# A change to a kernel

A Trainium2 kernel in raw Bass. Each change is traced through the code before it is run; then its result is given, and at the end why.

## The inputs

From the reference program:

~~~python
kernel_name = 'mk_flamingo_gated_d1_seqx_r4_e6a9f2'
~~~

The reference program's inputs, by name, type and shape:

~~~text
x: float32 [4, 512, 256]
ctx_1024: float32 [4, 1024, 256]
g_xattn: float32 [1]
g_ffn: float32 [1]
L0_xattn_cos: float32 [1024, 32]
L0_xattn_sin: float32 [1024, 32]
L0_xattn_ln_lat_g: float32 [256]
L0_xattn_ln_lat_b: float32 [256]
L0_xattn_ln_ctx_g: float32 [256]
L0_xattn_ln_ctx_b: float32 [256]
L0_xattn_Wq: float32 [256, 1024]
L0_xattn_Wkv: float32 [256, 2048]
L0_xattn_Wo: float32 [1024, 256]
L0_xattn_bo: float32 [256]
L0_ffn_w1: float32 [4, 256, 1024]
L0_ffn_b1: float32 [4, 1024]
L0_ffn_w2: float32 [4, 1024, 256]
L0_ffn_b2: float32 [4, 256]
L0_ffn_wr: float32 [256, 4]
L0_ffn_br: float32 [4]
~~~

## The kernel

This version passes the check below. Parts that the changes do not touch are left out, as marked.

~~~python
from contextlib import ExitStack
import concourse.bass as bass
from concourse import mybir
ALU = mybir.AluOpType
ACT = mybir.ActivationFunctionType
F32 = mybir.dt.float32
F32R = mybir.dt.float32r
EPS = 1e-5
CLIP = 11.0
EXP_LOW, EXP_HIGH = 1.6701700790245659e-05, 59874.14171519782
def flamingo_kernel(nc, x, ctx_in, g_xattn, g_ffn, cos, sin, lat_g, lat_b, ctx_g, ctx_b, w_q, w_kv, w_o, b_o,
                    w_1, b_1, w_2, b_2, w_r, b_r, out):
    P = 128
    B, N, D = x.shape
    S = ctx_in.shape[1]
    INNER = w_q.shape[1]
    HALF = cos.shape[1]
    DH = 2 * HALF
    E, _, HID = w_1.shape
    KT = D // P
    UNITS = INNER // (4 * DH)
    UW = 4 * DH
    ST = S // P
    NT = N // P
# ... lines 25 to 28 left out
    MT = HID // P
    EARLY = (B - 1) * NT
    TS = 256
    TOKENS = B * N
    JOBS = (2 * TOKENS) // TS + E - 1
    FULL = (2 * EARLY * P) // TS - E + 1
    OPEN = FULL + E
# ... lines 36 to 41 stand in the diff
            return stack.enter_context(nc.sbuf_tensor(name, [P] + shape, dt))
        def ps(name, width):
            return stack.enter_context(nc.psum_tensor(name, [P, width], F32))
        def sem(name):
            return stack.enter_context(nc.semaphore(name))
        w2all = sb("w2all", [E * 2 * MT * D], F32R)
# ... lines 48 to 51 left out
        lat_t = acts[:, 4 * S:4 * S + 4 * N].rearrange("p (l k n) -> p l k n", l=2, k=KT)
        o_sp = acts[:, 4 * S + 4 * N:].rearrange("p (l q n) -> p l q n", l=2, q=2)
        x_k = acts[:, 4 * S:4 * S + 4 * N].rearrange("p (t l k n) -> p t l k n", t=2, l=2, k=KT)
        q_hid = sb("q_hid", [8 * N], F32R)
        q_sp = q_hid[:, 0:4 * N].rearrange("p (r l n) -> p r l n", r=2, l=2)
        hid_sp = q_hid[:, 0:4 * N].rearrange("p (r l n) -> p r l n", r=4, l=2)
# ... lines 58 to 62 left out
        pall = prob[:].rearrange("p a h n -> p (a h n)")
        wkv_raw = pall.rearrange("p (u k w n) -> p u k w n", u=4, k=KT, w=2)
        acc = sb("acc", [2, 2 * N])
        xacc = sb("xacc", [B * NT, D])
# ... lines 67 to 70 left out
        rows = sb("rows", [4, REC])
        more = sb("more", [4, REC])
# ... lines 73 to 94 left out
        sel = sb("sel", [4, 2, 2])
        target = sb("target", [4, 2], mybir.dt.int32)
        r_keep = sb("r_keep", [48])
# ... lines 98 to 131 left out
        f_neg = f_stats[:, 40:40 + 2 * NT]
        f_mv = f_stats[:, 96:128].rearrange("p (t c) -> p t c", c=2)
        f_rs = f_stats[:, 128:160].rearrange("p (a t) -> p a t", a=2)
# ... lines 135 to 140 stand in the diff
        temp = lat_r[:].rearrange("p t d -> p (t d)")
        blank = temp[:, 760:760 + REC]
        r_counts = temp[:, 0:96]
# ... lines 144 to 165 left out
        y_all = [lat_r[:], acc[:, 0, :].rearrange("p (t d) -> p t d", t=NT), more[:, :, 0:D]]
# ... lines 167 to 170 left out
        mi = ps("mi", N)
        hb = [kv[:], sc[0][:, 0:N], sc[0][:, N:2 * N], pv[:]]
        yb = [sc[1][:, 0:N], sc[1][:, N:2 * N]]
        xs_d = nc.dram_tensor("slots_x", [JOBS * TS, REC], F32)
        ys_d = nc.dram_tensor("tokens_y", [2 * TOKENS, D], F32)
# ... lines 176 to 186 left out
        const2 = sem("const2")
# ... lines 188 to 239 left out
        slots_clear = sem("slots_clear")
# ... lines 241 to 249 left out
        s_tr = sem("s_tr")
        s_high = sem("s_high")
        s_ready = sem("s_ready")
# ... lines 253 to 259 stand in the diff
        cs_out = sem("cs_out")
        y_took = sem("y_took")
        z_took = sem("z_took")
        ld_b2 = sem("ld_b2")
        ld_c = [sem("ld_c0"), sem("ld_c1")]
# ... lines 265 to 270 stand in the diff
        f_ldw = [sem("f_ldw0"), sem("f_ldw1")]
        f_stat = sem("f_stat")
        f_agg = sem("f_agg")
# ... lines 274 to 287 left out
        w_low = sem("w_low")
# ... lines 289 to 293 left out
        h_mm = sem("h_mm")
# ... lines 295 to 298 left out
        y_mm = sem("y_mm")
        fin = sem("fin")
# ... lines 301 to 309 left out
        QH = N // 2
# ... lines 311 to 314 left out
        def wait(eng, semaphore, count):
            if count > 0:
                eng.wait_ge(semaphore, count)
# ... lines 318 to 333 left out
        def piece_raw(piece):
            i = RAW_OF[piece]
            spare = more[:].rearrange("p t d -> p (t d)")[:, 0:1024]
# ... lines 337 to 339 left out
        def piece_of(piece, part):
            if piece < KT:
                return w1_of(0, piece, part)
            at = (piece - KT) * 2048 + part * 1024
            return w2all[:, at:at + 1024]
        def hidden_bank(n):
            return sc[1][:, N:2 * N] if n in (3, 7) else hb[n % 4]
        def w1_of(job, k, part):
            if job % 2 == 0:
                return acts[:, (part * KT + k) * 1024:(part * KT + k + 1) * 1024]
            if part == 0:
                return q_hid[:, 4 * N + k * 1024:4 * N + (k + 1) * 1024]
            return (wq[:].rearrange("p l k n -> p (l k n)"), acts[:, 4 * S + 4 * N:4 * S + 4 * N + 1024])[k]
        def w2_of(e, m, part):
            return w2all[:, bass.ds(e * 4096 + (m // 4 * 2 + part) * 1024 + m % 4 * D, D)]
# ... lines 355 to 366 left out
        def raw_of(job, k):
            if job == 1:
                return wraw[:, k * 1024:(k + 1) * 1024]
            at = (job % 2 * KT + k) * 1024
# ... lines 371 to 393 left out
        def _(sp):
            def bcast(v):
                return v.rearrange("(a n) -> a n", a=1).to_broadcast([P, v.shape[0]])
            def load_ctx(b, t):
                wait(sp, c_tr, tile_no(b, t) - 3)
# ... lines 399 to 405 left out
            def load_wo(b, u, last):
# ... lines 407 to 410 left out
                for g in range(4):
                    half, h = g // 2, g % 2
                    at = h * DH + half * 32
                    sp.dma_start(w_raw[g * 32:(g + 1) * 32], w_o[u * UW:(u + 1) * UW, :].rearrange("(q p) n -> p q n", p=P)
                                 [at:at + 32]).then_inc(ld_wo, 16)
# ... lines 416 to 419 left out
            def before():
# ... lines 421 to 427 left out
                sp.dma_start(xacc[:, 0:NT, :], x[0].rearrange("(a p) d -> p a d", p=P)).then_inc(ld_x[0], 16)
# ... lines 429 to 441 left out
                for t in range(1, B):
                    sp.dma_start(xacc[:, t * NT:(t + 1) * NT, :], x[t].rearrange("(a p) d -> p a d", p=P)).then_inc(ld_x[1], 16)
            def step(b, u, s, last):
# ... lines 445 to 452 left out
                    load_ctx(b + 1, i - LOAD)
                if last and i == STEPS:
# ... lines 455 to 460 stand in the diff
                if last and u == UNITS - 1:
                    for piece in LOADS_AT[s]:
                        load_piece(piece, expert[0])
# ... lines 464 to 467 left out
            expert = [None]
            def load_piece(piece, e):
# ... lines 470 to 483 left out
                else:
                    src = w_2[(piece - KT) // 2].rearrange("(h m p) n -> h p m n", h=2, p=P)[(piece - KT) % 2]
                    sp.dma_start(piece_raw(piece).rearrange("p (m n) -> p m n", n=D), src).then_inc(ld_p[i], 16)
            def load_slots(k):
# ... lines 488 to 492 left out
                wait(sp, s_tr, k - 1)
                wait(sp, chosen, k - 1)
                sp.dma_start(x_slots[:, k % 2], xs_d[k * TS:(k + 1) * TS, :].rearrange("(i p) d -> p i d", p=P)
                             ).then_inc(ld_slot[k % 2], 16)
            def load_weights(job):
# ... lines 498 to 504 left out
                else:
                    sp.wait_ge(w_low, job - 2)
                at = job % 2 * KT * 1024
# ... lines 508 to 510 left out
            def load_constant(n):
                if n == 0:
                    sp.wait_ge(p_low, PIECES)
                wait(sp, c_took, 2 * (n - 1))
# ... lines 515 to 517 left out
            def load_tokens(n):
                b, r = n // 2, n % 2
                if n == 0:
                    sp.wait_ge(cs_mm, 1)
                    sp.wait_ge(y_done[0], 32 * ((DONE + 1) // 2))
                    sp.wait_ge(y_done[1], 32 * (DONE // 2))
# ... lines 524 to 535 stand in the diff
            sp.dma_start(b2_rows, b_2[:]).then_inc(ld_b2, 16)
            load_constant(0)
            load_constant(1)
# ... lines 539 to 543 left out
                if 6 <= k < 13:
                    load_constant(2 * (k - 5))
                    load_constant(2 * (k - 5) + 1)
# ... lines 547 to 558 stand in the diff
        def _(pool):
            g = nc.gpsimd
            def ctx_scale(b, t):
# ... lines 562 to 565 left out
            def lat_scale(b):
# ... lines 567 to 570 left out
                def chain(ins):
                    n[0] = n[0] + 1
                    ins.then_inc(l_ch, 1)
                    pool.wait_ge(l_ch, n[0])
# ... lines 575 to 580 left out
                g.tensor_tensor(e1, e2, r, ALU.mult).then_inc(l_scale, 1)
            def wq_low(b, u):
                pool.wait_ge(wq_high, b * UNITS + u + 1)
                g.tensor_tensor(wq[:, 1], w_raw[:], wq[:, 0].bitcast(F32), ALU.subtract).then_inc(wq_ready, 1)
            def wo_low(b, u):
                pool.wait_ge(wo_high, b * UNITS + u + 1)
                g.tensor_tensor(wo[:, 1], w_raw[:], wo[:, 0].bitcast(F32), ALU.subtract).then_inc(wo_ready, 1)
            def rotate(b, u, t):
# ... lines 589 to 591 left out
                wait(pool, rot, n)
                g.tensor_tensor(rot_s[:].rearrange("p (h a c) -> p h a c", h=4, a=2), kh[:, :, ::-1, :],
                                sinb[:, t].unsqueeze(1).to_broadcast([P, 4, 2, HALF]), ALU.mult).then_inc(rot2, 1)
# ... lines 595 to 602 left out
            def rows_scale(lo, hi):
                pool.wait_ge(f_kept, hi // NT)
                n = hi - lo
                g.tensor_tensor(f_rs[:, 0, lo:hi], f_mv[:, lo:hi, 1], eps[:, 0:1].to_broadcast([P, n]), ALU.add).then_inc(f_eps, 1)
                pool.wait_ge(f_eps, 1 if lo == 0 else 2)
                g.tensor_tensor(f_rs[:, 1, lo:hi], f_rs[:, 0, lo:hi], mhalf[:, 0:1].to_broadcast([P, n]),
                                ALU.pow).then_inc(f_rstd, 1)
                if lo == 0:
                    pool.wait_ge(f_rstd, 1)
                    g.tensor_tensor(f_neg, f_mv[:, 0:hi, 0], f_rs[:, 1, 0:hi], ALU.mult).then_inc(neg_mean, 1)
                    pool.wait_ge(neg_mean, 1)
                    g.tensor_scalar(f_neg, f_neg, -1.0, None, ALU.mult).then_inc(neg_mean, 1)
            def scatter(n):
# ... lines 616 to 622 stand in the diff
                    pool.wait_ge(rows_out, NT)
                if n == 16:
                    pool.wait_ge(rec_out, 3)
# ... lines 626 to 629 left out
            def scatter_late(n):
                j, r = EARLY + n // 2, n % 2
                if n == 0:
                    pool.wait_ge(r_routed, 2)
                    pool.wait_ge(rec_out, 4)
                g.indirect_dma_start(xs_d[:], bass.IndirectOffsetOnAxis(ap=route[:, r, j:j + 1], axis=0),
                                     scatter_row(j), None,
# ... lines 637 to 642 stand in the diff
                                         bounds_check=2 * TOKENS - 1, oob_is_err=False).then_inc(y_done[k % 2], 16)
            def w1_low(job, chunk):
                k, cols = chunk // 2, slice(chunk % 2 * 512, (chunk % 2 + 1) * 512)
# ... lines 646 to 650 left out
                low = g.tensor_tensor(w1_of(job, k, 1)[:, cols], raw_of(job, k)[:, cols],
                                      w1_of(job, k, 0)[:, cols].bitcast(F32), ALU.subtract)
                if chunk == 3:
                    low.then_inc(w_low, 1)
            def before():
# ... lines 656 to 659 left out
                g.memset(more[:], 0.0).then_inc(f_norm, NT)
# ... lines 661 to 663 left out
                g.affine_select(out=ident[:], in_=ident[:], compare_op=ALU.not_equal, fill=1.0, base=0,
                                pattern=[[-1, P]], channel_multiplier=1).then_inc(const, 1)
                g.affine_select(out=tri[:], in_=ones[:], compare_op=ALU.is_gt, fill=0.0, base=0,
                                pattern=[[1, P]], channel_multiplier=-1).then_inc(const2, 1)
                g.iota(index[:], pattern=[[1, 24]], base=0, channel_multiplier=0,
                       allow_small_or_imprecise_dtypes=True).then_inc(const2, 1)
                g.iota(spans[:], pattern=[[TS, 6]], base=TS, channel_multiplier=0,
                       allow_small_or_imprecise_dtypes=True).then_inc(const2, 1)
                g.iota(token[:], pattern=[[P, B * NT]], base=-FAR, channel_multiplier=1,
                       allow_small_or_imprecise_dtypes=True).then_inc(const2, 1)
                g.iota(below[:], pattern=[[1, E + 1], [-1, E]], base=0, channel_multiplier=0,
                       allow_small_or_imprecise_dtypes=True).then_inc(const2, 1)
                pool.wait_ge(const2, 5)
                g.tensor_scalar(below[:], below[:], 0.0, None, ALU.is_gt).then_inc(const2, 1)
# ... lines 678 to 688 left out
            def step(b, u, s, last):
# ... lines 690 to 708 left out
                if last and i == STEPS:
                    pool.wait_ge(l_tr, 2 * B)
                    g.memset(blank, 0.0).then_inc(zeroed, 1)
# ... lines 712 to 714 left out
            for job in range(1, JOBS):
                for chunk in range(4):
                    w1_low(job, chunk)
                for n in range(*LATE_SCATTERS.get(job, (0, 0))):
                    scatter_late(n)
                if job == 2:
# ... lines 721 to 728 stand in the diff
            def bcast(v):
                return v.rearrange("(a n) -> a n", a=1).to_broadcast([P, v.shape[0]])
            def k_split(b, u, t):
                act.wait_ge(k_tr, kv_no(b, u, t) + 1)
                a.activation(k_part(u, t, 0), tr[:, 0:UW].rearrange("p (j s) -> p j s", j=2), ACT.Copy).then_inc(k_out, 1)
            def kv_evac(b, u, t):
                act.wait_ge(kv_ready, kv_no(b, u, t) + 1)
                wait(act, rot2, kv_no(b, u, t))
                bank = kv_bank(b, u, t)
                a.activation(k_raw[:], bank[:, 0:UW], ACT.Copy).then_inc(kraw_out, 1)
                a.activation(val[:, u % 2, t, :], bank[:, UW:2 * UW], ACT.Copy).then_inc(kv_out, 1)
            def ctx_affine(b, t, bank, high=True):
                act.wait_ge(c_tr, tile_no(b, t) + 1)
                wait(act, c_ready, tile_no(b, t))
                for dst in ((ctx_t[:, 0, :, t * P:(t + 1) * P], c_aff) if high else (c_aff,)):
                    for k in range(KT):
                        last = a.activation(dst[:, k, :], bank[:, k * P:(k + 1) * P], ACT.Identity,
                                            scale=affine[:, 2, k:k + 1], bias=affine[:, 3, k:k + 1])
                last.then_inc(c_affd, 1)
            def lat_affine(b, hf, bank):
                act.wait_ge(l_tr, b * 2 + hf + 1)
                wait(act, l_ready, b * 2 + hf)
                if hf == 0 and b:
                    act.wait_ge(f_lmm, 2 * b + 1)
                for dst in (lat_t[:, 0, :, hf * QH:(hf + 1) * QH], l_aff):
                    for k in range(KT):
                        last = a.activation(dst[:, k, :], bank[:, k * QH:(k + 1) * QH], ACT.Identity,
                                            scale=affine[:, 0, k:k + 1], bias=affine[:, 1, k:k + 1])
                last.then_inc(l_affd, 1)
            def o_round(b, p):
                act.wait_ge(o_norm, pair_no(b, p) + 1)
                a.activation(o_sp[:, 0, p % 2, :], recip[:], ACT.Copy).then_inc(o_high, 1)
# ... lines 761 to 766 left out
            def wq_round(b, u):
                act.wait_ge(ld_wq, (b * UNITS + u + 1) * 16)
                a.activation(wq[:, 0], w_raw[:], ACT.Copy).then_inc(wq_high, 1)
            def wo_round(b, u):
                act.wait_ge(ld_wo, (b * UNITS + u + 1) * 64)
                a.activation(wo[:, 0], w_raw[:], ACT.Copy).then_inc(wo_high, 1)
            def q_round(b, p):
                act.wait_ge(q_mm, pair_no(b, p) + 1)
                a.activation(q_sp[:, p % 2, 0, :], mi[:], ACT.Copy).then_inc(q_high, 1)
# ... lines 776 to 830 left out
            def step(b, u, s, last):
# ... lines 832 to 859 left out
                if last and i == R_RANK + 1:
                    act.wait_ge(f_diff, 1)
                    a.activation(f_tmp[:, 0:EARLY, :], f_logit[:, 0:EARLY, :], ACT.Exp).then_inc(f_exp, 1)
# ... lines 863 to 873 left out
            def gelu(n):
                job, m = n // MT, n % MT
                act.wait_ge(h_mm, n + 1)
                h = hidden_bank(n)[:, 0:TS]
                a.activation(h, h, ACT.Gelu, bias=b1k[:, n:n + 1]).then_inc(h_act, 1)
                if m in ACT_HIGHS:
                    act.wait_ge(h_act, n + 1)
                    wait(act, y_mm, n - 3)
                    a.activation(hid_sp[:, n % 4, 0, 0:TS], h, ACT.Identity, bias=ngbk[:, n:n + 1]).then_inc(h_higha, 1)
            def bias_gelu(lo, hi, part):
# ... lines 884 to 886 left out
                a.activation(ngbk[:, lo:hi], gbk[:, lo:hi], ACT.Copy, scale=-1.0).then_inc(ngbk_done, 1)
# ... lines 888 to 890 left out
            for n in range(JOBS * MT):
# ... lines 892 to 903 left out
                if job == LATE_RANK - 1 and m == 6:
                    x_out(B, 0, tr[:], 0)
                    x_out(B, 1, mi[:], 1)
                if job == LATE_RANK and m == 6:
                    act.wait_ge(f_diff, 2)
# ... lines 909 to 922 stand in the diff
            v = nc.vector
            def ctx_stats(b, t):
                dve.wait_ge(ld_ctx[t % 4], b * (16 * ST // 4) + 16 * (t // 4 + 1))
                v.bn_stats(c_bn[:, t % 4, :], rows[:, t % 4, 0:D]).then_inc(c_st, 1)
            def ctx_aggregate(b, t):
                v.bn_aggr(c_mv[:, t % 4, :], c_bn[:, t % 4, :]).then_inc(c_ag, 1)
            def ctx_norm(b, t):
                dve.wait_ge(c_rstd, tile_no(b, t) + 1)
                v.tensor_scalar(rows[:, t % 4, 0:D], rows[:, t % 4, 0:D], c_mv[:, t % 4, 0:1], c_rs[:, t % 4, 1:2],
                                ALU.subtract, ALU.mult).then_inc(c_norm, 1)
            def ctx_low(b, t):
                dve.wait_ge(c_affd, tile_no(b, t) + 1)
                v.tensor_tensor(ctx_t[:, 1, :, t * P:(t + 1) * P], c_aff[:], ctx_t[:, 0, :, t * P:(t + 1) * P].bitcast(F32),
                                ALU.subtract).then_inc(c_ready, 1)
            def ctx_split(t):
# ... lines 938 to 940 left out
                v.tensor_tensor(ctx_t[:, 1, :, t * P:(t + 1) * P], c_aff[:], ctx_t[:, 0, :, t * P:(t + 1) * P].bitcast(F32),
                                ALU.subtract).then_inc(c_ready, 1)
            def k_low(b, u, t):
                dve.wait_ge(k_out, kv_no(b, u, t) + 1)
                v.tensor_tensor(k_part(u, t, 1), tr[:, 0:UW].rearrange("p (j s) -> p j s", j=2),
                                k_part(u, t, 0).bitcast(F32), ALU.subtract).then_inc(k_ready, 1)
            def lat_stats(b, t):
                first = b == 0
                dve.wait_ge(ld_x[0 if first else 1], 16 if first else 16 * (B - 1))
                row = xacc[:, b * NT + t, :]
                v.bn_stats(l_bn[:, t, :], row).then_inc(l_st, 1)
            def lat_aggregate(b, t):
                v.bn_aggr(l_mv[:, t, :], l_bn[:, t, :]).then_inc(l_ag, 1)
            def lat_norm(b, t):
                dve.wait_ge(l_scale, b + 1)
                row = xacc[:, b * NT + t, :]
                v.tensor_scalar(lat_r[:, t, :], row, l_mv[:, t, 0:1], l_rs[:, 0, t:t + 1],
                                ALU.subtract, ALU.mult).then_inc(l_norm, 1)
            def lat_low(b, hf):
                dve.wait_ge(l_affd, b * 2 + hf + 1)
                sl = slice(hf * QH, (hf + 1) * QH)
                v.tensor_tensor(lat_t[:, 1, :, sl], l_aff[:], lat_t[:, 0, :, sl].bitcast(F32),
                                ALU.subtract).then_inc(l_ready, 1)
# ... lines 964 to 1015 left out
            def residual(b, u, hf, bank=mi):
                dve.wait_ge(wo_mm, (b * UNITS + u) * 2 + hf + 1)
                dst = xacc[:, b * NT + 2 * hf:b * NT + 2 * hf + 2, :]
# ... lines 1019 to 1157 left out
            def rows_bias(j, first):
                if first == 0:
                    dve.wait_ge(ld_bo, 16)
                row = row_at(xacc, j)
# ... lines 1162 to 1166 left out
            def rows_keep(b):
                dve.wait_ge(f_agg, b * NT + NT)
                dst = f_mv[:, b * NT:(b + 1) * NT, :]
# ... lines 1170 to 1182 left out
            def logits(b, hf):
                dve.wait_ge(f_lmm, 2 * b + hf + 2)
                at = b * NT + 2 * hf
# ... lines 1186 to 1192 left out
            def chain(ins):
                n_chain[0] += 1
                ins.then_inc(f_chain, 1)
                dve.wait_ge(f_chain, n_chain[0])
# ... lines 1197 to 1232 left out
            def take_counts():
                dve.wait_ge(r_count, 1)
                v.tensor_copy(r_counts, tr[:, UW:UW + 2 * EARLY * E]).then_inc(r_read, 1)
# ... lines 1236 to 1251 left out
            def route_slots():
# ... lines 1253 to 1260 left out
                v.tensor_copy(route[:, :, 0:EARLY], r_slot[:, :, 0:EARLY]).then_inc(r_routed, 1)
# ... lines 1262 to 1272 left out
            def tile_biases(lo, hi):
                K = hi - lo
                held = r_owner[:, lo:hi]
                v.tensor_tensor(mine[:, lo:hi, :], held.unsqueeze(2).to_broadcast([P, K, E]),
                                index[:, 0:E].unsqueeze(1).to_broadcast([P, K, E]), ALU.is_equal).then_inc(mine_out, 1)
                b1e = b1t[:].rearrange("p (e m) -> p e m", e=E)
                for e in range(E):
                    ins = v.scalar_tensor_tensor(r_bias[:, e, 0:K], held.unsqueeze(2).to_broadcast([P, K, MT]), float(e),
                                                 b1e[:, e].unsqueeze(1).to_broadcast([P, K, MT]), ALU.is_equal, ALU.mult)
                chain(ins)
                v.tensor_reduce(b1k[:, lo * MT:hi * MT].rearrange("p (k m) -> p k m", m=MT),
# ... lines 1284 to 1290 stand in the diff
                chain(v.tensor_copy(r_counts[:, 0:2 * NT * E], mi[:, 2 * P:2 * P + 2 * NT * E]))
                totals = r_counts[:, NT * E:2 * NT * E].rearrange("p (t e) -> p e t", e=E)
                chain(v.tensor_reduce(r_num, totals, mybir.AxisListType.X, ALU.add))
                chain(v.tensor_tensor(r_num, r_num, r_rem, ALU.add))
                chain(v.tensor_tensor(r_over[:, :, 0:2], r_num.unsqueeze(2).to_broadcast([P, E, 2]),
                                      spans[:, 0:2].unsqueeze(1).to_broadcast([P, E, 2]), ALU.is_gt))
                chain(v.tensor_reduce(r_tiles, r_over[:, :, 0:2], mybir.AxisListType.X, ALU.add))
                chain(v.tensor_tensor(r_prod[:, 0:E], below[:, 0:E], r_tiles.unsqueeze(1).to_broadcast([P, E, E]), ALU.mult))
# ... lines 1299 to 1304 left out
            def late_places():
                place = r_counts[:, 0:NT * E].rearrange("p (t e) -> p t e", e=E)
                at, fit = r_pos[:, 0:NT], r_fit[:, 0:NT]
# ... lines 1308 to 1314 left out
            def late_slots():
                places(r_pos[:, 0:NT], f_rank[:, EARLY:, :], NT)
                v.tensor_copy(route[:, :, EARLY:], r_slot[:, :, 0:NT]).then_inc(r_routed, 1)
# ... lines 1318 to 1324 left out
            def piece_low(piece):
                dve.wait_ge(p_high, piece + 1)
                v.tensor_tensor(piece_of(piece, 1), piece_raw(piece), piece_of(piece, 0).bitcast(F32),
                                ALU.subtract).then_inc(p_low, 1)
            def slots_low(k):
                dve.wait_ge(s_high, k + 1)
                v.tensor_tensor(x_k[:, k % 2, 1], slot_bank(k)[:].rearrange("p (k n) -> p k n", k=KT), x_k[:, k % 2, 0].bitcast(F32),
                                ALU.subtract).then_inc(s_ready, 1)
# ... lines 1333 to 1345 left out
            def constant(n):
# ... lines 1347 to 1351 left out
                for i in range(2):
                    src, c = w2_st[:, n % 2, i], gb[:, e * MT + 2 * q + i:e * MT + 2 * q + i + 1]
                    if n == i == 0:
                        v.tensor_scalar(c_part, src, c, None, ALU.mult).then_inc(c_took, 1)
                    else:
                        dve.wait_ge(c_took, 2 * n + i)
                        v.scalar_tensor_tensor(c_part, src, c, c_part, ALU.mult, ALU.add).then_inc(c_took, 1)
            def constant_sum():
                dve.wait_ge(cs_mm, 1)
                v.tensor_scalar(csum, mi[:, 0:D], fgate, None, ALU.mult).then_inc(cs_out, 1)
                dve.wait_ge(cs_out, 1)
            def finish(t):
                dst = xacc[:, t * NT:(t + 1) * NT, :]
                v.tensor_tensor(dst, dst, csum.unsqueeze(1).to_broadcast([P, NT, D]), ALU.add).then_inc(fin, 1)
            def hidden(n):
                dve.wait_ge(h_act, n + 1)
                wait(dve, y_mm, n - 3)
                m = n % MT
                src, dst, c = hidden_bank(n)[:, 0:TS], hid_sp[:, n % 4], gbk[:, n:n + 1]
                if m in ACT_HIGHS:
                    dve.wait_ge(h_higha, n // MT * len(ACT_HIGHS) + ACT_HIGHS.index(m) + 1)
                else:
                    v.tensor_scalar(dst[:, 0, 0:TS], src, c, None, ALU.subtract).then_inc(h_high, 1)
                    own = [q for q in range(MT) if q not in ACT_HIGHS]
                    dve.wait_ge(h_high, n // MT * len(own) + own.index(m) + 1)
                v.scalar_tensor_tensor(dst[:, 1, 0:TS], src, c, dst[:, 0, 0:TS].bitcast(F32),
                                       ALU.subtract, ALU.subtract).then_inc(h_ready, 1)
            def copy_slots(k):
                dve.wait_ge(y_mm, (k + 1) * MT)
                wait(dve, y_done[k % 2], 32 * (k // 2))
                for i in range(2):
                    last = v.tensor_scalar(y_st[:, k % 2, i], yb[k % 2][:, i * D:(i + 1) * D], sel[:, k % 4, i, 0:1], None,
                                           ALU.mult)
                last.then_inc(y_copied, 1)
            def add_tokens(n):
                b = n // 2
                dve.wait_ge(ld_y[n % 3], 16 * (n // 3 + 1))
                dve.wait_ge(fin, B)
# ... lines 1390 to 1401 stand in the diff
                job, m = n // MT, n % MT
                if n == OPEN * MT:
                    dve.wait_ge(gbk_done, 2)
# ... lines 1405 to 1408 left out
                    normalise(B - 1, PAIRS - 1)
                if n == 2:
                    o_low(B - 1, PAIRS - 1)
# ... lines 1412 to 1423 stand in the diff
                        rows_stats(EARLY + t, t)
                if job == 1 and m == 0:
# ... lines 1426 to 1429 left out
                if job == 1 and m in (6, 7):
                    late_norm(EARLY + 2 * (m - 6))
# ... lines 1432 to 1438 left out
                if job == LATE_RANK + 1:
# ... lines 1440 to 1443 left out
                    if m == 6:
                        last_gates(EARLY, B * NT)
                    if m == 7:
                        late_slots()
                        records(EARLY)
# ... lines 1449 to 1454 left out
                    constant(2 * (job - 6) + m - 5)
                if job == 14 and m == 7:
# ... lines 1457 to 1469 stand in the diff
            def three(dst, lhs, rhs, start, stop, **kw):
                mm(dst, lhs(0), rhs(0), start=start, stop=False, **kw)
                mm(dst, lhs(0), rhs(1), start=False, stop=False, **kw)
                return mm(dst, lhs(1), rhs(0), start=False, stop=stop, **kw)
            def ctx_turn(b, t, bank):
                pe.wait_ge(c_norm, tile_no(b, t) + 1)
                for k in range(KT):
                    last = nc.tensor.transpose(bank[:, k * P:(k + 1) * P], rows[:, t % 4, k * P:(k + 1) * P], ident[:])
# ... lines 1478 to 1492 left out
            def kv_make(b, u, t):
                pe.wait_ge(c_ready, tile_no(b, t) + 1)
                wait(pe, rot1, t - 1 if is_first(b, u) else kv_no(b, u, t))
# ... lines 1496 to 1500 left out
            def k_turn(b, u, t):
                pe.wait_ge(rot, kv_no(b, u, t) + 1)
                wait(pe, k_ready, kv_no(b, u, t))
# ... lines 1504 to 1506 left out
            def score(b, u, s, i):
# ... lines 1508 to 1512 left out
                wait(pe, exp_done[i], step_no(b, u, s))
# ... lines 1514 to 1519 left out
            def values(b, u, s):
# ... lines 1521 to 1525 left out
                for i in range(2):
                    pe.wait_ge(clamped[i], step_no(b, u, s) + 1)
                    for g in range(4):
                        half, h = g // 2, g % 2
                        at = (2 * j + h) * DH + half * 32
# ... lines 1531 to 1533 left out
            def denominators(b, p):
                for i in range(2):
                    pe.wait_ge(summed[i], (pair_no(b, p) + 1) * 3)
                    for g in range(4):
                        half, h = g // 2, g % 2
                        at = h * N + half * QH
# ... lines 1540 to 1542 left out
            def direct(b, u, s):
# ... lines 1544 to 1548 left out
                for i in range(2):
                    for g in range(4):
                        half, h = g // 2, g % 2
                        at = h * N + half * QH
# ... lines 1553 to 1577 left out
            def count_slots():
                pe.wait_ge(r_masked, 1)
                pe.wait_ge(const2, 3)
                at = UW + EARLY * E
# ... lines 1582 to 1587 left out
            def late_counts():
                pe.wait_ge(r_masked, 2)
                at, end = 2 * P, 2 * P + NT * E
# ... lines 1591 to 1680 left out
            def hidden(n):
                job, m = n // MT, n % MT
                if m == 0:
                    pe.wait_ge(s_ready, job + 1)
                    if job:
                        pe.wait_ge(w_low, job)
# ... lines 1687 to 1694 left out
                for k in range(KT):
                    last = three(hidden_bank(n)[:, 0:TS], lambda l: w1_of(job, k, l)[:, m * P:(m + 1) * P],
                                 lambda l: x_k[:, job % 2, l, k, :], k == 0, k == KT - 1)
                last.then_inc(h_mm, 1)
            expert = [None]
            def outputs(n):
                job, m = n // MT, n % MT
# ... lines 1702 to 1704 left out
                if m == 0:
                    wait(pe, y_copied, job - 1)
                    if job in (0, OPEN):
                        pe.wait_ge(r_owned, 1 + job // OPEN)
                    expert[0] = pe.value_load(expert_of(job), min_val=0, max_val=E - 1)
                for i in range(2):
                    last = three(yb[job % 2][:, i * D:(i + 1) * D], lambda l: hid_sp[:, n % 4, l, i * P:(i + 1) * P],
                                 lambda l: w2_of(expert[0], m, l), m == 0 and i == 0, m == MT - 1 and i == 1,
                                 skip_group_check=True)
                last.then_inc(y_mm, 1)
            def constants():
                pe.wait_ge(c_took, 2 * E * NT)
                pe.wait_ge(ld_b2, 16)
                mm(mi[:, 0:D], ones[:], c_part, start=True, stop=False)
                mm(mi[:, 0:D], ones[0:E, :], b2_rows, start=False, stop=True).then_inc(cs_mm, 1)
# ... lines 1720 to 1725 left out
            for n in range(JOBS * MT):
                job, m = n // MT, n % MT
# ... lines 1728 to 1740 left out
                if job == LATE_RANK - 1 and m == 5:
# ... lines 1742 to 1745 left out
                    x_turn(1, mi)
                if job == LATE_RANK - 1 and m == 7:
                    pe.wait_ge(f_raw, 2 * B + 2)
                    router(B, 0, mi, 0, 0)
                    router(B, 1, mi, 1, 2)
                if job == LATE_RANK and m == 4:
                    pe.wait_ge(f_lout, 2 * B + 2)
# ... lines 1753 to 1758 stand in the diff
def kernel(**inputs):
    import numpy as np
    import concourse.bacc as bacc
# ... lines 1762 to 1772 left out
~~~

## The check

Each version is built for the chip and then run in the instruction-level simulator with its race detector on. The run must end, and the outputs must be finite and agree with the reference within bounds. A version can fail by a data race, a semaphore race, a deadlock, NaN or inf, wrong values, a read of memory that it has not written, or a refusal by the build. The simulator fills memory that was never written with NaN and refuses most reads of bytes that still belong to an earlier tile.

## Change 1, to the kernel above

~~~diff
--- before.py
+++ after.py
@@ -36,6 +36,7 @@
     DONE = (2 * EARLY * P) // TS + E
     REC = D + 2 * E
     FAR = 4 * TOKENS
+    LAST = JOBS - 1
     assert (P, KT, ST, NT, STEPS, DH, N) == (128, 2, 8, 4, ST, 64, 512)
     with ExitStack() as stack:
         def sb(name, shape, dt=F32):
@@ -135,6 +136,11 @@
         c_part = recip[:, 0:D]
         csum = recip[:, D:2 * D]
         b2_rows = k_raw[0:E]
+        z_rows = pall[:, 0:2 * 4 * D].rearrange("p (r i d) -> p r i d", r=2, d=D)
+        slot_no = pall[:, 4 * N:5 * N]
+        hot = q_hid[:, 4 * N:6 * N].rearrange("p (i n) -> p i n", i=2)
+        y_sp = q_hid[:, 6 * N:8 * N].rearrange("p (i l d) -> p i l d", i=2, l=2)
+        local = r_keep[:, 28:32].rearrange("p (a i) -> p a i", a=2)
         w2_st = acc[:, 0, :].rearrange("p (b m n) -> p b m n", b=2, m=2)
         xt_raw = [l_aff[:], w_raw[:]]
         y_st = acc[:, 1, :].rearrange("p (b i n) -> p b i n", b=2, i=2)
@@ -253,7 +259,7 @@
         y_copied = sem("y_copied")
         y_done = [sem("y_done0"), sem("y_done1")]
         ld_y = [sem(f"ld_y{i}") for i in range(3)]
-        ld_z = [sem(f"ld_z{i}") for i in range(NT)]
+        ld_z = sem("ld_z")
         gbk_done = sem("gbk_done")
         ngbk_done = sem("ngbk_done")
         cs_mm = sem("cs_mm")
@@ -265,6 +271,9 @@
         c_took = sem("c_took")
         chosen = sem("chosen")
         late_scattered = sem("late_scattered")
+        hot_ready = sem("hot_ready")
+        y_high = sem("y_high")
+        y_late = sem("y_late")
         rec_out = sem("rec_out")
         g_eps = sem("g_eps")
         g_rstd = sem("g_rstd")
@@ -455,6 +464,10 @@
                     sp.wait_ge(zeroed, 1)
                     sp.dma_start(xs_d[:].rearrange("(t p) d -> p t d", p=P),
                                  blank.unsqueeze(1).to_broadcast([P, JOBS * TS // P, REC])).then_inc(slots_clear, 16)
+                    for r in range(2):
+                        at = r * TOKENS + (B - 1) * N
+                        sp.dma_start(ys_d[at:at + N, :].rearrange("(t p) d -> p t d", p=P),
+                                     blank[:, 0:D].unsqueeze(1).to_broadcast([P, NT, D])).then_inc(slots_clear, 16)
                 if last and i == 3 * STEPS - 3:
                     sp.wait_ge(r_owned, 1)
                     expert[0] = sp.value_load(owner[0:1, 0:1], min_val=0, max_val=E - 1)
@@ -524,12 +537,13 @@
                 wait(sp, y_took, n - 2)
                 at = r * TOKENS + b * N
                 sp.dma_start(y_all[n % 3], ys_d[at:at + N, :].rearrange("(i p) d -> p i d", p=P)).then_inc(ld_y[n % 3], 16)
-            def load_last(i):
-                if i == 0:
-                    sp.wait_ge(y_done[0], 32 * ((JOBS + 1) // 2))
-                    sp.wait_ge(y_done[1], 32 * (JOBS // 2))
-                at = (B - 1) * N + i * P
-                sp.dma_start(rows[:, i, 0:D], ys_d[at:at + P, :]).then_inc(ld_z[i], 16)
+            def load_last():
+                sp.wait_ge(y_done[0], 32 * (JOBS // 2))
+                sp.wait_ge(y_done[1], 32 * (JOBS // 2))
+                sp.wait_ge(w_low, JOBS - 1)
+                for r in range(2):
+                    at = r * TOKENS + (B - 1) * N
+                    sp.dma_start(z_rows[:, r], ys_d[at:at + N, :].rearrange("(i p) d -> p i d", p=P)).then_inc(ld_z, 16)
             attention(before, step)
             load_weights(2)
             sp.wait_ge(rot, B * BS)
@@ -547,12 +561,14 @@
             for n in range(2 * (B - 1)):
                 load_tokens(n)
             for b in range(B - 1):
-                sp.wait_ge(y_took, 2 * b + 2)
+                if b == B - 2:
+                    load_last()
+                    sp.wait_ge(y_late, 2)
+                else:
+                    sp.wait_ge(y_took, 2 * b + 2)
                 sp.dma_start(out[b].rearrange("(a p) d -> p a d", p=P), xacc[:, b * NT:(b + 1) * NT, :]).then_inc(stored, 16)
-            for i in range(NT):
-                load_last(i)
             for i in range(0, NT, 2):
-                sp.wait_ge(z_took, 2 * i + 2)
+                sp.wait_ge(z_took, 2 + i // 2 + 1)
                 sp.dma_start(out[B - 1][i * P:(i + 1) * P, :], xacc[:, EARLY + i, :]).then_inc(stored, 16)
             sp.wait_ge(stored, 16 * (B - 1 + NT))
         @block.gpsimd
@@ -616,7 +632,7 @@
                 j, r = (n // 2 + (2 * NT, 0, NT)[n // 8]) % EARLY, n % 2
                 if n == 0:
                     pool.wait_ge(r_routed, 1)
-                    pool.wait_ge(slots_clear, 16)
+                    pool.wait_ge(slots_clear, 48)
                     pool.wait_ge(rec_out, 1)
                 if n == 8:
                     pool.wait_ge(rec_out, 2)
@@ -637,6 +653,8 @@
                                      bounds_check=JOBS * TS - 1, oob_is_err=False).then_inc(late_scattered, 16)
             def scatter_y(k):
                 pool.wait_ge(y_copied, k + 1)
+                if k == 0:
+                    pool.wait_ge(slots_clear, 48)
                 for i in range(2):
                     g.indirect_dma_start(ys_d[:], bass.IndirectOffsetOnAxis(ap=target[:, k % 4, i:i + 1], axis=0),
                                          y_st[:, k % 2, i, :], None,
@@ -721,8 +739,16 @@
                     rows_scale(EARLY, B * NT)
                 if job > 1:
                     scatter_y(job - 2)
+            g.iota(slot_no, pattern=[[1, N]], base=0, channel_multiplier=0,
+                   allow_small_or_imprecise_dtypes=True).then_inc(const2, 1)
             scatter_y(JOBS - 2)
-            scatter_y(JOBS - 1)
+            for r in range(2):
+                n = 2 * (B - 2) + r
+                pool.wait_ge(ld_y[n % 3], 16 * (n // 3 + 1))
+                pool.wait_ge(fin, B)
+                wait(pool, y_late, r)
+                dst = xacc[:, (B - 2) * NT:(B - 1) * NT, :]
+                g.tensor_tensor(dst, dst, y_all[n % 3], ALU.add).then_inc(y_late, 1)
         @block.scalar
         def _(act):
             a = nc.scalar
@@ -909,14 +935,12 @@
                     a.activation(f_tmp[:, EARLY:, :], f_logit[:, EARLY:, :], ACT.Exp).then_inc(f_exp, 1)
                 if job == LATE_RANK + 5 and m == 6:
                     bias_gelu(OPEN * MT, JOBS * MT, 1)
-            act.wait_ge(y_done[0], 32 * ((JOBS + 1) // 2))
-            act.wait_ge(y_done[1], 32 * (JOBS // 2))
-            act.wait_ge(y_took, 2 * (B - 1))
-            for i in range(NT):
-                at = TOKENS + (B - 1) * N + i * P
-                act.dma_start(more[:, i, 0:D], ys_d[at:at + P, :]).then_inc(ld_z[i], 16)
+            act.wait_ge(y_mm, JOBS * MT)
+            for i in range(2):
+                a.activation(y_sp[:, i, 0], yb[LAST % 2][:, i * D:(i + 1) * D], ACT.Copy,
+                             scale=sel[:, LAST % 4, i, 0:1]).then_inc(y_high, 1)
             for i in range(1, NT, 2):
-                act.wait_ge(z_took, 2 * i + 2)
+                act.wait_ge(z_took, 2 + i // 2 + 1)
                 act.dma_start(out[B - 1][i * P:(i + 1) * P, :], xacc[:, EARLY + i, :]).then_inc(stored, 16)
         @block.vector
         def _(dve):
@@ -1284,7 +1308,7 @@
                                 r_bias[:, :, 0:K].rearrange("p e k m -> p k m e"),
                                 mybir.AxisListType.X, ALU.add).then_inc(r_biased, 1)
             def route_biases():
-                dve.wait_ge(slots_clear, 16)
+                dve.wait_ge(slots_clear, 48)
                 tile_biases(0, OPEN)
             def late_spill():
                 dve.wait_ge(r_count, 2)
@@ -1390,12 +1414,29 @@
                 wait(dve, y_took, n)
                 dst = xacc[:, b * NT:(b + 1) * NT, :]
                 v.tensor_tensor(dst, dst, y_all[n % 3], ALU.add).then_inc(y_took, 1)
-            def add_last(i):
-                dve.wait_ge(ld_z[i], 16 * 2)
-                row = xacc[:, EARLY + i, :]
-                for r in range(2):
-                    wait(dve, z_took, 2 * i + r)
-                    v.tensor_tensor(row, row, (rows, more)[r][:, i, 0:D], ALU.add).then_inc(z_took, 1)
+            def last_places():
+                chain(v.tensor_scalar(local[:, 0], sel[:, LAST % 4, :, 1], float(FAR - (B - 1) * N), None, ALU.add))
+                chain(v.tensor_scalar(local[:, 1], local[:, 0], float(TOKENS), -float(TOKENS), ALU.is_ge, ALU.mult))
+                chain(v.tensor_tensor(local[:, 0], local[:, 0], local[:, 1], ALU.add))
+            def one_hot(i):
+                if i == 0:
+                    dve.wait_ge(const2, 7)
+                    dve.wait_ge(h_mm, LAST * MT)
+                v.tensor_scalar(hot[:, i], slot_no, local[:, 0, i:i + 1], None, ALU.is_equal).then_inc(hot_ready, 1)
+            def split_last(i):
+                dve.wait_ge(y_high, i + 1)
+                v.scalar_tensor_tensor(y_sp[:, i, 1], yb[LAST % 2][:, i * D:(i + 1) * D], sel[:, LAST % 4, i, 0:1],
+                                       y_sp[:, i, 0].bitcast(F32), ALU.mult, ALU.subtract).then_inc(y_copied, 1)
+            def add_rows(r):
+                dve.wait_ge(ld_z, 32)
+                wait(dve, z_took, r)
+                dst = xacc[:, EARLY:, :]
+                v.tensor_tensor(dst, dst, z_rows[:, r], ALU.add).then_inc(z_took, 1)
+            def add_last(half):
+                dve.wait_ge(cs_mm, half + 2)
+                dve.wait_ge(z_took, 2)
+                dst = xacc[:, EARLY + 2 * half:EARLY + 2 * half + 2, :].rearrange("p t d -> p (t d)")
+                v.tensor_tensor(dst, dst, hb[half][:], ALU.add).then_inc(z_took, 1)
             piece_low(PIECES - 1)
             dve.wait_ge(gbk_done, 1)
             for n in range(JOBS * MT):
@@ -1412,12 +1453,14 @@
                 if n == 4:
                     residual(B - 1, UNITS - 1, 0)
                     residual(B - 1, UNITS - 1, 1, pv)
-                if m == 2 and job:
+                if job and m == (1 if job == LAST else 2):
                     copy_slots(job - 1)
                 if m == 3 and job + 1 < JOBS:
                     slots_low(job + 1)
                 if m == 4 and job + 1 < JOBS:
                     choose(job + 1)
+                    if job + 1 == LAST:
+                        last_places()
                 if job == 0 and m in (6, 7):
                     dve.wait_ge(wo_out, B * UNITS * 2)
                     for t in range(2 * m - 12, 2 * m - 10):
@@ -1457,13 +1500,19 @@
                     constant_sum()
                 if job in (15, 16) and m in (5, 7):
                     finish(2 * (job - 15) + m // 7)
-                if job == 17 and m in (5, 7):
-                    add_tokens(m // 7)
-                if job == 18 and m % 2:
-                    add_tokens(2 + m // 2)
-            copy_slots(JOBS - 1)
-            for i in range(NT):
-                add_last(i)
+                if job == LAST - 1 and m > 4:
+                    add_tokens(m - 5)
+                if job == LAST and m == 2:
+                    add_tokens(3)
+                if job == LAST and m in (4, 5):
+                    one_hot(m - 4)
+            dve.wait_ge(y_mm, JOBS * MT)
+            for i in range(2):
+                split_last(i)
+            for r in range(2):
+                add_rows(r)
+            for half in range(2):
+                add_last(half)
         @block.tensor
         def _(pe):
             mm = nc.tensor.matmul
@@ -1753,6 +1802,19 @@
                     late_counts()
                 if job == 14 and m == 4:
                     constants()
+            pe.wait_ge(hot_ready, 2)
+            for half in range(2):
+                for i in range(2):
+                    for l in range(2):
+                        if half == l == 0:
+                            pe.wait_ge(y_high, i + 1)
+                        if half == 0 and l == 1:
+                            pe.wait_ge(y_copied, JOBS - 1 + i + 1)
+                        for t in range(2):
+                            at = (2 * half + t) * P
+                            last = mm(hb[half][:, t * D:(t + 1) * D], hot[:, i, at:at + P], y_sp[:, i, l, :],
+                                      start=i == l == t == 0, stop=i == l == t == 1, skip_group_check=True)
+                last.then_inc(cs_mm, 1)
 INPUTS = ["x", "ctx_1024", "g_xattn", "g_ffn", "L0_xattn_cos", "L0_xattn_sin", "L0_xattn_ln_lat_g", "L0_xattn_ln_lat_b",
           "L0_xattn_ln_ctx_g", "L0_xattn_ln_ctx_b", "L0_xattn_Wq", "L0_xattn_Wkv", "L0_xattn_Wo", "L0_xattn_bo",
           "L0_ffn_w1", "L0_ffn_b1", "L0_ffn_w2", "L0_ffn_b2", "L0_ffn_wr", "L0_ffn_br"]
~~~

### Trace

1. The hunks in order.
- `LAST = JOBS - 1`.
- New views: `z_rows`, `slot_no` in `pall`; `hot`, `y_sp` in `q_hid` (F32R); `local` in `r_keep`.
- `ld_z` becomes one semaphore; new `hot_ready`, `y_high`, `y_late`.
- SP zeroes the last batch's rows of `ys_d` from `blank`, on `slots_clear`.
- `load_last` loads both ranks into `z_rows`.
- SP tail: the store of `out[B-2]` waits `y_late`; new `z_took` counts.
- `slots_clear` waits become 48 (Pool twice, DVE once).
- Pool: iota into `slot_no`, no `scatter_y(JOBS - 1)`, two adds into `xacc`.
- ACT: `y_sp[:, i, 0]` from `yb`, no loads into `more`.
- DVE: `last_places`, `one_hot`, `split_last`, `add_rows`, `add_last`, schedule moved.
- PE: one-hot matmuls into `hb[0]`, `hb[1]`, incrementing `cs_mm`.

2. Numbers. KT=2 gives D=256, N=512, MT=8. The old schedule has six `add_tokens`, so B=4, and `job == 18` is last: JOBS=19 = 16+E-1, E=4. LAST=18, EARLY=12, FULL=9, OPEN=13, DONE=16, REC=264, TOKENS=2048. `LAST % 2` = 0, `LAST % 4` = 2.

3. Do the counts meet?
- `y_done`: `scatter_y` runs k=0..17, nine per parity, 32 each: 288. `32 * (JOBS // 2)` = 288.
- `w_low`: jobs 1..18 give 18 = JOBS-1.
- `y_copied`: `copy_slots` 0..17 gives 18, `split_last` gives 19, 20; PE waits 19, 20.
- `z_took`: `add_rows` 1, 2; `add_last` 3, 4; stores for i=0,1 wait 3, for i=2,3 wait 4, matching the halves.
- `cs_mm`: 1 from `constants`, then 2, 3; `add_last` waits `half + 2`.
- `const2`: 6 printed increments plus the iota give 7. Lines 678-688 are left out.
- `slots_clear`: three DMAs, all printed waits at 48; `ld_z` 32 for two DMAs.
- `stored`: 3+2+2 = 7 stores, wait 16·7.
Every wait has its exact total.

4. Deadlock? DVE `add_tokens(3)` at job 18, m=2 waits `ld_y[0]` ≥ 32; `load_tokens(3)` waits `y_took` ≥ 1, given in job 17. `load_tokens(5)` waits `y_took` ≥ 3, given at job 17, m=7. `copy_slots(17)` at m=1 needs `y_mm` 144, and `hidden(147)` needs that count too; where PE places `outputs(143)` is in left-out lines 1728-1740. If PE issues it within a lag that only needs DVE's `hidden(143)`, no cycle forms. Pool's iota follows `w1_low(18, 3)` and `scatter_y(16)`, neither needing DVE past job 18, m=1. `load_last` waits only on Pool. No printed cycle.

5. `slot_no` is `pall[2048:2560]`, `z_rows` is `pall[0:2048]`; disjoint. `raw_of` uses `at = (job % 2 * KT + k) * 1024`; its tensor is on a left-out line, and `wkv_raw` suggests `pall`. If so, even jobs use 0..2048 and odd jobs 2048..4096. `z_rows` overlaps job 18's raw: `sp.wait_ge(w_low, JOBS - 1)` covers Pool's reads, and `w1_low`'s own wait (646-650, left out) ties in the high copy. `slot_no` overlaps job 17's k=0 raw, read by `w1_low(17, 0)` and `(17, 1)` on Pool itself. The iota has no wait of its own. Between them stand `w1_low(17, 2..3)`, `scatter_y(15)`, job 18's four lows and `scatter_y(16)` with `pool.wait_ge(y_copied, 17)`. Chain: `copy_slots(16)` sits at DVE job 17, m=2, after `hidden(136)`, which waits `h_act` 137, after `h_mm` 137, after `pe.wait_ge(w_low, 17)`. `w_low` 17 rides on chunk 3 of job 17, later on the same in-order engine than chunks 0 and 1. The write-after-read is thereby ordered through semaphores.

6. `hot` is `q_hid[2048:3072]`, `y_sp` is `q_hid[3072:4096]`: both are `w1_of(odd, k, 0)`. Last reader: PE job 17 and Pool's `w1_low(17)`. `one_hot` waits `h_mm` ≥ 144, which closes both. ACT waits `y_mm` ≥ 152, later still. No job 19 rewrites them.

7. PSUM bank: `yb[0]` is `sc[1][:, 0:N]`, 512 fp32, one 2 KiB bank; i=0 and i=1 are its two halves. ACT after `y_mm` 152 issues two activations back to back: i=0 then i=1. DVE `split_last(0)` waits `y_high` ≥ 1 only, then reads `yb[0][:, 0:256]` while ACT's i=1 copy reads `yb[0][:, 256:512]`. Nothing orders these two: ACT's second activation carries no wait, and DVE's first does not wait `y_high` 2. Same bank, all four quadrants. The Trainium skill, "PSUM — Partial Sum Buffer", states that any two engines on one bank and quadrant collide, ScalarE read against VectorE read included, even on disjoint columns. In the printed passing lines, ACT and DVE share a bank only in order: `hidden` waits `h_act`, and for ACT_HIGHS waits `h_higha`; `k_low` waits `k_out` covering the whole read. Here the overlap is the natural timing: DVE starts when ACT's first copy ends, which is when ACT's second runs. This is an unordered bank conflict.

8. PE's final writes to `hb[0]`=`kv`, `hb[1]`=`sc[0][:, 0:N]`. Last readers: DVE `hidden(148)`, `hidden(149)`. `hot_ready` 2 is issued around m=5; for half 0 the first matmul also waits `y_high` 1, after `y_mm` 152, which needs `outputs(151)` and so all hidden reads. Ordered. `add_last(0)` reads `kv` while PE writes `sc[0]`: another bank. Accumulation: `start` only on i=l=t=0; the t=1 columns find cleared bits and overwrite, as that page allows for disjoint columns.

9. Operands. `one_hot` writes F32R like `hidden` does into `hid_sp`; both matmul operands are F32R. `split_last` has one PSUM input. `hb[half][:]` is 512 wide, equal to `dst` of 2·256. The ACT scale `sel[:, 2, i, 0:1]` comes from `choose(18)` on DVE at job 17, ordered through `slots`/`y_mm` chains. `last_places` reads `sel[..., 1]` right after `choose`; whether `choose` ends in a wait is in left-out lines. Whether `r_keep[28:32]` is free is also left out.

10. `blank` lies in `lat_r`. The zeroing DMAs read it; DVE's `route_biases` now waits 48 before reuse. Pool adds for n=4, 5 wait `ld_y`, `fin` ≥ 4, `y_late`; they write `xacc` rows 8..11, while `add_rows` writes 12..15. `y_all[1]` and `acc[:, 0]`, `y_all[2]` loads are released by `y_took` n-2. `add_rows` after `finish(3)` is ordered since `add_tokens` waited `fin` ≥ B on DVE.

11. Values. Rows the last job owns stay zero in `ys_d` and arrive by matmul; `local` folds rank 1 by −2048; padding slots with `FAR` offsets match no column or carry their gate. This presumes job 18 holds only last-batch tokens, which DONE=16 for early loads already implies.

12. Weighing. Counts close, no printed cycle, operands look legal. The fault certain from printed lines is step 7: ACT's second read and DVE's first read of one PSUM bank have no order on any schedule. Possible earlier faults (`last_places` after `choose`, `r_keep` reuse) rest on unseen lines and rank lower. The forecast is a data race reported as a PSUM bank conflict on `sc[1]`'s first bank at the kernel's tail; a pass would need the detector to ignore read-against-read on a bank.

Verdict before the run: it fails with a data race (chance of passing: 30 in 100).

### Result

The version failed with a data race.

~~~text
PsumBankConflict: PSUM bank conflict (core 0): DVE READ(sc1) and the earlier Activation READ(sc1) both use PSUM bank 2, partitions 0-31, and nothing orders them: the earlier instruction is Activation instruction #1269 and engine DVE is only synchronized with Activation instructions through #1268.
Prior Instruction I-4896 : ACT Activation out=[dt.float32r@q_hid_set+3584:[[4096, 128], [1, 256]]] in=[dt.float32@sc1_set+256:[[1024, 128], [1, 256]], 0, dt.float32@sel_set+10:[[16, 128], [1, 1]], 0] func=ActivationFunctionType.Copy  update:S[y_high]++1
Current Instruction I-8885 : DVE TensorScalarPtr wait:S[y_high]>=1 out=[dt.float32r@q_hid_set+3328:[[4096, 128], [1, 256]]] in=[dt.float32@sc1_set:[[1024, 128], [1, 256]], dt.float32@sel_set+8:[[16, 128], [1, 1]], dt.float32@q_hid_set+3072:[[4096, 128], [1, 256]]] op0=AluOpType.mult reverse0=False op1=AluOpType.subtract reverse1=False apply_transpose=False is_tensor_scalar_addr=False is_scalar_tensor_tensor=True is_tensor_tensor_scan=False negate_second_output=False  update:S[y_copied]++1
~~~

## Trying a fix

Step 7 found this. The current instruction is `split_last(0)`, whose wait is `y_high` >= 1; the prior one, Activation #1269, is the copy with i=1, which reads sc1 at +256. DVE must wait for both copies, so `y_high` 2.

~~~diff
--- before.py
+++ after.py
@@ -1425,5 +1425,5 @@
                 v.tensor_scalar(hot[:, i], slot_no, local[:, 0, i:i + 1], None, ALU.is_equal).then_inc(hot_ready, 1)
             def split_last(i):
-                dve.wait_ge(y_high, i + 1)
+                dve.wait_ge(y_high, 2)
                 v.scalar_tensor_tensor(y_sp[:, i, 1], yb[LAST % 2][:, i * D:(i + 1) * D], sel[:, LAST % 4, i, 0:1],
                                        y_sp[:, i, 0].bitcast(F32), ALU.mult, ALU.subtract).then_inc(y_copied, 1)
~~~

Both ACT copies increment `y_high` on completion, so a wait for 2 puts every ACT read of bank 2 before `split_last(0)`; the second call already waited for 2. ACT needs nothing from DVE after `y_mm` 152, so no cycle forms, and no total changes. PE's final writes go to other banks. Left-out lines still bear on `r_keep` and `choose`, and the one-hot tail has not yet been seen to finish, but its printed counts and values agree. Chance of passing: 86 in 100.

The patched version passed the check.

The run confirms that waiting for both copies closes the reported pair and that no second fault lay behind it in the simulator; it was not run on a chip. The patch cures the fault. It gives up the overlap of `split_last(0)` with ACT's second copy. Holding that copy until `y_copied` 19 would also order the pair. The forecast's "ACT needs nothing from DVE after `y_mm` 152" is false: ACT later waits `z_took`, but after both copies.

## Why change 1 failed

The rule goes by PSUM bank and 32-partition quadrant, not by byte, and comes from the Trainium skill, "PSUM — Partial Sum Buffer". A chip would raise `PSUM_COLLISION` and could return wrong data when the reads overlap (not run). The kernel before the change had no ScalarE read of `yb[0]` in its printed lines; `copy_slots` read it on DVE alone.

The trace in hindsight. Step 7 decided it. Step 11's inference from DONE holds: with TS = 256, EARLY = 12, P = 128 and E = 4, DONE = 3072 // 256 + 4 = 16, and the patched version loads all early rows after the scatters of jobs 0 to 15 and its values pass, so job 18 owns none of them. Steps 4, 5, 9 and 11 rested on left-out lines. The patch touches neither `last_places`, `r_keep` nor the iota, and it passed, so those doubts raise no fault in the simulator.

To carry over. When a change lets two engines use PSUM, as in an evacuation split between ScalarE and VectorE, work out the bank and quadrant of each access. If the two engines share a bank and quadrant, check that every access there by one engine is ordered, before or after, against every access there by the other, reads of other columns included.
